# A change to a kernel

A Trainium2 kernel in raw Bass. Each change is traced through the code before it is run; then its result is given, and at the end why.

## The inputs

From the reference program:

~~~python
kernel_name = 'mk_metaformer_d1_conv_nchw128_r2_27ddea'
_drawn_inputs = setup_inputs
def setup_inputs(seed: int=0):
    np.random.seed(seed)
    _w = jnp.asarray
    def _rec_inputs():
        import jax
        import jax.numpy as jnp
        _gk = jax.random.key(seed)
        x = -7.109e-05 + 0.9999 * jax.random.normal(jax.random.fold_in(_gk, 1), (8, 64, 128, 128), jnp.float32)
        return x
    x = _rec_inputs()
    def _L0_conv_setup():
        import jax, jax.numpy as jnp
        import numpy as np
        C = 64
        GROUPS = 8
        EPS = 1e-05
        key = jax.random.key(seed)
        ks = jax.random.split(key, 7)
        x = jax.random.normal(ks[0], (8, C, 128, 128), dtype=jnp.float32)
        gn_w = jax.random.normal(ks[1], (C,), dtype=jnp.float32) * 0.02 + 1.0
        gn_b = jax.random.normal(ks[2], (C,), dtype=jnp.float32) * 0.02
        w1 = jax.random.normal(ks[3], (C, C), dtype=jnp.float32) * (1.0 / np.sqrt(C))
        b1 = jax.random.normal(ks[4], (C,), dtype=jnp.float32) * 0.02
        w2 = jax.random.normal(ks[5], (C, C), dtype=jnp.float32) * (1.0 / np.sqrt(C))
        b2 = jax.random.normal(ks[6], (C,), dtype=jnp.float32) * 0.02
        return {'x': x, 'gn_w': gn_w, 'gn_b': gn_b, 'w1': w1, 'b1': b1, 'w2': w2, 'b2': b2}
    _L0_conv_all = _L0_conv_setup()
    _L0_conv_in = {k: v for k, v in _L0_conv_all.items() if k in ('gn_w', 'gn_b', 'w1', 'b1', 'w2', 'b2')}
    del _L0_conv_all
    def _L0_ffn_setup():
        import jax, jax.numpy as jnp
        import numpy as np
        B, S, D, E, H, O, K = (256, 1024, 64, 32, 256, 64, 8)
        key = jax.random.key(seed)
        k0, k1, k2, k3 = jax.random.split(key, 4)
        x = jax.random.normal(k0, (B, S, D), dtype=jnp.float32)
        gate_w = jax.random.normal(k1, (E, D), dtype=jnp.float32) * (1.0 / np.sqrt(D))
        gate_b = jnp.zeros((E,), dtype=jnp.float32)
        weight1 = jax.random.uniform(k2, (E, D + 1, H), dtype=jnp.float32, minval=-1.0, maxval=1.0) * (1.0 / np.sqrt(D + 1))
        weight2 = jax.random.uniform(k3, (E, H + 1, O), dtype=jnp.float32, minval=-1.0, maxval=1.0) * (1.0 / np.sqrt(H + 1))
        return {'x': x, 'gate_w': gate_w, 'gate_b': gate_b, 'weight1': weight1, 'weight2': weight2}
    _L0_ffn_all = _L0_ffn_setup()
    _L0_ffn_in = {k: v for k, v in _L0_ffn_all.items() if k in ('gate_w', 'gate_b', 'weight1', 'weight2')}
    del _L0_ffn_all
    return {'x': x, 'L0_conv_gn_w': _L0_conv_in['gn_w'], 'L0_conv_gn_b': _L0_conv_in['gn_b'], 'L0_conv_w1': _L0_conv_in['w1'], 'L0_conv_b1': _L0_conv_in['b1'], 'L0_conv_w2': _L0_conv_in['w2'], 'L0_conv_b2': _L0_conv_in['b2'], 'L0_ffn_gate_w': _L0_ffn_in['gate_w'], 'L0_ffn_gate_b': _L0_ffn_in['gate_b'], 'L0_ffn_weight1': _L0_ffn_in['weight1'], 'L0_ffn_weight2': _L0_ffn_in['weight2']}
def setup_inputs(seed=0):
    import zlib
    import numpy as np
    out = dict(_drawn_inputs(seed))
    spreads = {'L0_ffn_gate_b': (0.0, 0.8)}
    factors = {'L0_conv_gn_w': 7.238,
     'L0_conv_gn_b': 8.0,
     'L0_conv_b1': 21.524,
     'L0_conv_b2': 5.331,
     'L0_ffn_gate_w': 8.0,
     'L0_ffn_weight1': 8.0,
     'L0_ffn_weight2': 8.0}
    for name, (base, spread) in spreads.items():
        noise = np.random.default_rng([zlib.crc32(name.encode()), seed]).standard_normal(out[name].shape)
        drawn = base * np.exp(spread * noise) if base else spread * noise
        out[name] = jnp.asarray(drawn.astype(out[name].dtype))
    for name, factor in factors.items():
        out[name] = (out[name] * factor).astype(out[name].dtype)
    return out
~~~

## The kernel

This version passes the check below. Parts that the changes do not touch are left out, as marked.

~~~python
from contextlib import ExitStack
import concourse.bass as bass
from concourse import mybir
F32 = mybir.dt.float32
F32R = mybir.dt.float32r
U32 = mybir.dt.uint32
ALU = mybir.AluOpType
ACT = mybir.ActivationFunctionType
AX = mybir.AxisListType
P = 128
C = 64
HALVES = 2
NB = 8
PIX = 128 * 128
HW = PIX // HALVES
CH = 512
SUB = 256
NCH = HW // CH
GRP = 4
NG = NCH // GRP
NE = 32
K = 8
HID = 256
EPS_C = 1e-6
EPS = 1e-5
GN_GROUP = 8
GATHERS = K * NE // P
ORDER = (0, 1, 5, 2, 3, 6, 4, 7)
SCATTERS = ((0, 0), (1, 0), (0, 1), (1, 1), (5, 0), (2, 0), (5, 1), (2, 1),
            (3, 0), (6, 0), (3, 1), (6, 1), (4, 0), (7, 0), (4, 1), (7, 1))
LOOPED = 5
def place(b):
    return (b % 2, b // 2) if b < LOOPED else (b - LOOPED + 2, 0)
PIECES = 4
PIECE = HW // 2 // PIECES
CAND = PIECES * K
MRG = 2 * CAND + PIECES
STEPS = NCH + 1
L_AT = {1: (0, 1), 2: (2, 3), 3: (4, 5), 8: (6, 7)}
C_AT = {s: tuple(range(GRP * (s - 4), GRP * (s - 3))) for s in range(4, 8)}
S_AT = {9: (0, 1), 10: (2, 3, 4, 5), 11: (6, 7, 8, 9), 12: (10, 11, 12, 13), 13: (14, 15)}
ADD_AT = {10: (0, 1), 11: (2, 3), 12: (4, 5), 13: (6, 7), 14: (8,), 15: (9,), 16: (10, 11)}
LATE_ADD_AT = {0: 12, 1: 13, 2: 14, 3: 15}
MAX_AT, FIND_AT, EXP_AT = {1: 0, 4: 1, 6: 2, 8: 3}, {2: 0, 5: 1, 7: 2, 10: 3}, {3: 0, 6: 1, 8: 2, 11: 3}
SUMX_AT = {0: (0, 1), 1: (2,), 2: (3,)}
PAIR_AT, NORM_AT = (10, 12, 14), (8, 9, 10)
MEAN_AT, RSTD_AT, GN_AT, MERGE_AT = 3, 8, 13, 11
NL, NSPREAD = 2 * PIECES, 2 * NCH
def spreads(s, p1, tl):
    def of(t):
        return ([("L", k) for k in L_AT.get(t, ())] if tl else []) + \
               ([("C", k) for k in C_AT.get(t, ())] + [("S", k) for k in S_AT.get(t, ())] if p1 else [])
    return of(s), sum(len(of(t)) for t in range(s))
def spread_pairs(it):
    if isinstance(it, int):
        return ((it + 1) * NSPREAD if it < 1 else
                2 * NSPREAD + (NL + NSPREAD) * min(it - 1, 6) + NL * max(it - 7, 0)) // 2
    return NSPREAD + (NL + NSPREAD) // 2 * (it - 1)
def chunk_of(s):
    return GRP * (s % GRP) + s // GRP
def spread_at(it, kind, k, p1, tl):
    every = [job for s in range(STEPS) for job in spreads(s, p1, tl)[0]]
    i = every.index((kind, k))
    return i % 2, spread_pairs(it) + i // 2 + 1
def mk_metaformer_kernel(nc, x, gn_w, gn_b, w1T, b1, w2T, b2, gateT, gate_b, e_w1, e_w2, *outs):
    ctx = ExitStack()
    with ctx:
        def sb(name, shape, dt=F32):
            return ctx.enter_context(nc.sbuf_tensor(name, shape, dt))
        def bank(name):
            return ctx.enter_context(nc.psum_tensor(name, [P, CH], F32))
        def sem(name):
            return ctx.enter_context(nc.semaphore(name))
# ... lines 74 to 96 left out
        esel = sb("esel", [P, NE])
        rep = sb("rep", [NE, P])
        iota = sb("iota", [NE, 4 * CAND])
        rowoff = sb("rowoff", [P, 1])
# ... lines 101 to 127 left out
        djunk = sb("djunk", [NE, 4 * PIECES])
        pv = sb("pv", [NE, 2 * K])
        pvm = sb("pvm", [P, 2 * GATHERS, 4])
        pvt = sb("pvt", [P, 2 * GATHERS])
# ... lines 132 to 137 left out
        def batches(ap):
            return ap.rearrange("p (b g c) -> p b g c", b=NB, g=GATHERS)
# ... lines 140 to 160 left out
        mrg_p = st1[0:NE, 0:4 * MRG]
        rep_p = st1[:, 300:300 + 2 * K]
        gn_p = st1[:, 340:342]
        gnb_p = st1[:, 344:345]
# ... lines 165 to 172 left out
        gn_steps, gnred_ready, gnps_done, gnv_ready = (sem(n) for n in ("gn_steps", "gnred_ready", "gnps_done", "gnv_ready"))
        gnln_done, gny_ready, gnbias_ready, w1n_ready = (sem(n) for n in ("gnln_done", "gny_ready", "gnbias_ready", "w1n_ready"))
        c_done, h_done, d_done, x1_done = (sem(n) for n in ("c_done", "h_done", "d_done", "x1_done"))
        e_done, lcopy_done, t_done, tok_done = (sem(n) for n in ("e_done", "lcopy_done", "t_done", "tok_done"))
# ... lines 177 to 180 left out
        top_ready, expl_done, mrg_done, bias_ready = (sem(n) for n in ("top_ready", "expl_done", "mrg_done", "bias_ready"))
        tval_done, pv_ready, rep_done, idx_ready = (sem(n) for n in ("tval_done", "pv_ready", "rep_done", "idx_ready"))
        rows_in = [sem("rows_in0"), sem("rows_in1")]
        scattered = [sem(f"scattered{i}") for i in range(len(outs))]
# ... lines 185 to 197 left out
        MEAN_STEPS, RSTD_STEPS, GN_STEPS, TAIL_STEPS = 1, 4, 7, 46
        def chunk(buf, s):
            j = chunk_of(s)
            return buf[:, CH * j:CH * (j + 1)]
        def piece(buf, i):
            return buf[:, PIECE * i:PIECE * (i + 1)]
        def used(eng, it, kind, k, p1, tl):
            bank, count = spread_at(it, kind, k, p1, tl)
            eng.wait_ge(bc_used[bank], count)
        def first(jobs):
            return len(jobs) // 2 if len(jobs) >= 4 else 0
        def wait(eng, s, value):
            if not isinstance(value, int) or value > 0:
                eng.wait_ge(s, value)
        def hold(eng, cell):
            eng.tensor_tensor(cell, second[:, 0:1], second[:, 0:1], ALU.mult)
        class Steps:
            def __init__(self, eng, s, base):
                self.eng, self.sem, self.base, self.n = eng, s, base, 0
            def __call__(self, ins):
                self.n += 1
                ins.then_inc(self.sem, 1)
                self.eng.wait_ge(self.sem, self.base + self.n)
        def newton(link, v, y, a, eps):
            link(nc.vector.scalar_tensor_tensor(out=a, in0=v, scalar=eps, in1=y, op0=ALU.add, op1=ALU.mult))
            link(nc.vector.scalar_tensor_tensor(out=a, in0=a, scalar=-0.5, in1=y, op0=ALU.mult, op1=ALU.mult))
# ... lines 224 to 226 left out
            def load(b, m, slot):
                for h in range(HALVES):
                    dst = xs[slot][C * h:C * h + C, :].rearrange("c (k q n) -> c k q n", k=GRP, q=NG)[:, :, m, :]
                    src = x_h[b, h, :, :, m, :] if isinstance(b, int) else \
                        x_h[bass.ds(b, 1), h, :, :, m, :].rearrange("a c m n -> (a c) m n")
                    sp.dma_start(dst, src).then_inc(x_in[m], 16)
# ... lines 233 to 235 left out
                for h in range(HALVES):
                    sp.dma_start(vecs[C * h:C * h + C, vec:vec + 1], src.rearrange("(c a) -> c a", a=1)).then_inc(w_in, 16)
            sp.dma_start(gate_bias[:], gate_b.rearrange("(e a) -> e a", a=1)).then_inc(w_in, 16)
            sp.wait_ge(const_d, 1)
            for h in range(HALVES):
                r = slice(C * h, C * h + C)
                sp.dma_start(w1bd[r, r], w1T).then_inc(w_in, 16)
                sp.dma_start(w2bd[r, r], w2T).then_inc(w_in, 16)
                sp.dma_start(gbd[r, NE * h:NE * h + NE], gateT).then_inc(w_in, 16)
            sp.wait_ge(sumx_done, 1)
            for m in range(NG):
                load(1, m, 1)
            def load_weights(part):
                e = slice(NE // 4 * part, NE // 4 * (part + 1))
                if part == 0:
                    sp.wait_ge(grp_done, 7 * NG)
                    sp.dma_start(eb2, e_w2[:, HID, :]).then_inc(ew_in, 16)
                sp.dma_start(ew1[:, e], e_w1[e].rearrange("e d n -> d e n")).then_inc(ew_in, 16)
                for k in range(2):
                    sp.dma_start(ew2[:, e, k, :], e_w2[e, k * P:(k + 1) * P, :].rearrange("e p o -> p e o")).then_inc(ew_in, 16)
            def iteration(it, par, loads, i=None):
                for s in range(NCH + 1):
                    if isinstance(it, int) and it == NB - 1 and s in (2, 5, 8, 11):
                        load_weights((s - 2) // 3)
                    if s < NCH:
                        sp.wait_ge(tok_done, it * NCH + s + 1)
                        if isinstance(it, int):
                            q, at = place(it)
                            dst = out_ts[q][at, chunk_of(s)]
                        else:
                            dst = out_ts[par][bass.ds(i + 1 - par, 1), chunk_of(s)].rearrange("a p h n -> (a p) h n")
                        sp.dma_start(dst, tok[s % 2][:].rearrange("p h t c -> p h (t c)")).then_inc(stored[s % 2], 16)
                    if loads and (s > GRP and s % GRP == 1 or s == NCH):
                        m = NG - 1 if s == NCH else s // GRP - 1
                        sp.wait_ge(grp_done, it * NG + m + 1)
                        load(it + 2, m, par)
            iteration(0, 0, True)
            with sp.Fori(0, 2) as i:
                iteration(2 * i + 1, 1, True, i)
                iteration(2 * i + 2, 0, True, i)
            iteration(5, 1, True)
            iteration(6, 0, False)
            iteration(7, 1, False)
        @block.tensor
        def _(pe):
            def sub_sum(dst, src, s, sub, start):
                c, q = s % GRP, 2 * (s // GRP) + sub
                col = CH * chunk_of(s) if src.shape[-1] == HW else CH * (s % GRP)
                return pe.matmul(dst[32 * c:32 * c + 32], stat_w[:, q, :], src[:, col + SUB * sub:col + SUB * sub + SUB],
                                 start=start, stop=True, skip_group_check=True)
            def sum_group(dst, src, m, first):
                for sub in range(2):
                    for c in range(GRP):
                        mm = sub_sum(dst, src, GRP * m + c, sub, first and m == 0 and sub == 0)
                return mm
            def spread_chunk(dst, stat, j):
                c = j // GRP
                for sub in range(2):
                    w = 2 * C * (2 * (j % GRP) + sub)
                    mm = pe.matmul(dst[:, SUB * sub:SUB * sub + SUB], spread[32 * c:32 * c + 32, w:w + 2 * C],
                                   stat[32 * c:32 * c + 32, :], start=True, stop=True)
                return mm
            def iteration(it, par, p1, p2, tl):
                b, n, t = it, it + 1, it - 1
                nxt = 1 - par
                def spread_stat(job, i, s):
                    kind, k = job
                    if kind == "L" and k == 0:
                        pe.wait_ge(rstd2_ready, t + 1)
                    if kind == "C" and k == 0:
                        pe.wait_ge(mean_ready, n + 1)
                        if not p2:
                            pe.wait_ge(const_v, 2)
                    if kind == "S" and k == 0:
                        pe.wait_ge(rstd_ready, n + 1)
                    wait(pe, bc_used[i % 2], spread_pairs(it) + i // 2)
                    if kind == "L":
                        for h in range(2):
                            j = 2 * k + h
                            c, w = j // GRP, 4 * C * (j % GRP)
                            mm = pe.matmul(bc[i % 2][:, SUB * h:SUB * h + SUB], spread[32 * c:32 * c + 32, w:w + 4 * C:2],
                                           rstd2_s[32 * c:32 * c + 32, :], start=True, stop=True)
                    else:
                        mm = spread_chunk(bc[i % 2], mean_s if kind == "C" else rstd_s, chunk_of(k))
                    mm.then_inc(bc_filled[i % 2], 1)
                def conv1(b, par, s):
                    if s == 0:
                        pe.wait_ge(w1n_ready, 2 * (b + 1))
                    wait(pe, h_done, NCH * b + s)
                    pe.matmul(pc[:], w1n[par][:], chunk(us[par], s), start=True, stop=True).then_inc(c_done, 1)
                def conv2(s):
                    pe.wait_ge(h_done, NCH * b + s + 1)
                    wait(pe, x1_done, NCH * b + s)
                    pe.matmul(pd[:], w2bd[:], hid[s % 2][:], start=True, stop=True).then_inc(d_done, 1)
                def logits_and_tokens(s):
                    pe.wait_ge(x1_done, NCH * b + s + 1)
                    wait(pe, lcopy_done, NCH * b + s)
                    col = CH * chunk_of(s)
                    for slot in range(2):
                        mm = pe.matmul(lgp[C * slot:C * slot + C], gcen[:],
                                       xs[par][:, col + SUB * slot:col + SUB * slot + SUB], start=True, stop=True)
                    mm.then_inc(e_done, 1)
                    wait(pe, tok_done, NCH * b + s)
                    for k in range(4):
                        mm = pe.transpose(pt[:, P * k:P * k + P], xs[par][:, col + k:col + CH:4], ident[:])
                    mm.then_inc(t_done, 1)
                for s in range(STEPS):
                    jobs, before = spreads(s, p1, tl)
                    jobs = [(job, before + i, s) for i, job in enumerate(jobs)]
                    if p2 and s + 1 < NCH:
                        conv1(b, par, s + 1)
                    for job in jobs[:first(jobs)]:
                        spread_stat(*job)
                    if p2 and s >= 1:
                        logits_and_tokens(s - 1)
                    if p2 and not p1 and s in PAIR_AT:
                        spread_pixels(PAIR_AT.index(s))
                    if not p1 and not p2 and s == 4:
                        pe.wait_ge(ew_in, 16 * 13)
                        pe.wait_ge(tok_done, NCH * NB)
                        for par in range(2):
                            mm = pe.matmul(pt[C * par:C * par + C, 0:NE], eb2, ident[0:NE, 0:NE], start=True, stop=True)
                        mm.then_inc(pex_done, 1)
                        pe.wait_ge(z_ready, 1)
                        pe.wait_ge(h_done, NCH * NB)
                        pool_rows(0, 6)
                    if p2 and s < NCH:
                        conv2(s)
                    if p1 and s == GN_AT + 1:
                        pe.wait_ge(gnred_ready, 2 * (n + 1))
                        if not p2:
                            pe.wait_ge(const_p, 2)
                            pe.wait_ge(w_in, 16 * 15)
                        pe.matmul(gn_p, gsel[:], gs[:], start=True, stop=True).then_inc(gnps_done, 1)
                    if tl and s == MERGE_AT + 1:
                        pe.wait_ge(top_ready, PIECES * (t + 1))
                        pe.wait_ge(expl_done, PIECES * (t + 1))
                        if p1:
                            pe.wait_ge(rstd_ready, n + 1)
                        for r in range(4):
                            mm = pe.matmul(mrg_p[:, MRG * r:MRG * r + MRG], ident[:, NE * r:NE * r + NE], cnd[:],
                                           start=True, stop=True)
                        mm.then_inc(mrg_done, 1)
                    for job in jobs[first(jobs):]:
                        spread_stat(*job)
                    if p1 and s - 1 in C_AT:
                        m = s - 1 - min(C_AT)
                        pe.wait_ge(sqc_done, NCH * n + GRP * (m + 1))
                        sum_group(st1[:, SUB:2 * SUB], sqc[:].rearrange("p g n -> p (g n)"), m, True).then_inc(sumsq_done, 1)
                    if p2 and s >= GRP and s % GRP == 0:
                        if s == GRP and tl:
                            pe.wait_ge(var2_ready, t + 1)
                        sum_group(st2[:, 0:SUB], xs[par][:], s // GRP - 1, True)
                    if p1 and s == GN_AT + 3:
                        pe.wait_ge(gnbias_ready, n + 1)
                        pe.matmul(gnb_p, w1bd[:], gt[:, 7:8], start=True, stop=True).then_inc(gnps_done, 1)
                    if tl and s == STEPS - 1:
                        pe.wait_ge(pv_ready, t + 1)
                        pe.matmul(rep_p, rep[:], pv[:], start=True, stop=True).then_inc(rep_done, 1)
                    if p1 and s == NCH:
                        conv1(n, nxt, 0)
                    if p2 and (s > GRP and s % GRP == 1 or s == NCH):
                        m = NG - 1 if s == NCH else s // GRP - 1
                        pe.wait_ge(sqx_done, NCH * b + GRP * (m + 1))
                        sum_group(st2[:, SUB:2 * SUB], sqx[:].rearrange("p g n -> p (g n)"), m, False).then_inc(grp_done, 1)
                    if p1 and s in SUMX_AT:
                        if s == 0:
                            wait(pe, w1n_ready, 2 * n)
                            if tl and (not isinstance(it, int) or it > 1):
                                wait(pe, idx_ready, t)
                        for m in SUMX_AT[s]:
                            pe.wait_ge(x_in[m], 32 * (n + 1))
                            mm = sum_group(st1[:, 0:SUB], xs[nxt][:], m, True)
                        if m == NG - 1:
                            mm.then_inc(sumx_done, 1)
            def pool_rows(b0, b1):
                for b in range(b0, b1):
                    for g in range(GATHERS):
                        mm = pe.matmul(pc[0:C, NE * b:NE * b + NE], zs[:, b, g, :], esel[:],
                                       start=(g == 0), stop=(g == GATHERS - 1))
                mm.then_inc(pool_done, 1)
            def spread_pixels(p):
                pe.wait_ge(diag_ready, p + 1)
                wait(pe, eq_ready, p - 1)
                pe.matmul(bc[p % 2][:], ones[:], diags[p], start=True, stop=True).then_inc(pxr_done, 1)
            pe.wait_ge(const_v, 1)
            iteration(-1, 1, True, False, False)
            pe.wait_ge(w_in, 16 * 15)
            pe.matmul(pe_b[:, 0:C], cen[:], gbd[:], start=True, stop=True).then_inc(const_t, 1)
            pe.wait_ge(const_v, 3)
            iteration(0, 0, True, True, False)
            with pe.Fori(0, 3) as i:
                iteration(2 * i + 1, 1, True, True, True)
                iteration(2 * i + 2, 0, True, True, True)
            iteration(7, 1, False, True, True)
            iteration(8, 0, False, False, True)
            spread_pixels(3)
            pe.wait_ge(z_ready, 2)
            pool_rows(6, NB)
            pe.wait_ge(pooled_ready, 1)
            for e in range(NE):
                grp, slot = e // 4, e % 4
                mm = pe.matmul(h_banks[grp // 2][32 * slot:32 * slot + 32, HID * (grp % 2):HID * (grp % 2) + HID],
                               pool_f[:, NB * e:NB * e + 32], ew1[:, e, :], start=True, stop=True, skip_group_check=True)
                if e % 8 == 7:
                    mm.then_inc(l1_done, 1)
            for i in range(4):
                pe.wait_ge(gelu_done, i + 1)
                if i == 3:
                    pe.wait_ge(eq_ready, 4)
                for k in range(4):
                    mm = pe.transpose(t_banks[i][:, P * k:P * k + P], hg[:, CH * i + P * k:CH * i + P * k + P], ident[:])
                mm.then_inc(t2_done, 1)
            for e in range(0, NE, 2):
                if e % 8 == 0:
                    pe.wait_ge(ht_ready, e // 8 + 1)
                for k in range(2):
                    for par in range(2):
                        col = 32 * (2 * (e // 4) + k) + NB * ((e + par) % 4)
                        mm = pe.matmul(pd[C * par:C * par + C, NB * (e // 2):NB * (e // 2) + NB], ew2[:, e + par, k, :],
                                       ht[:, col:col + NB], start=(k == 0), stop=(k == 1), skip_group_check=True)
            mm.then_inc(l2_done, 1)
            pe.wait_ge(eo_ready, 1)
            def expert_rows(half):
                for i, b in enumerate(ORDER[4 * half:4 * half + 4]):
                    mm = pe.matmul((pe_b, pd)[half][:, C * i:C * i + C], eot[:, P * b:P * b + P], id2[:], start=True, stop=True)
                mm.then_inc(ob_done, 1)
            def add_rows(i):
                b = ORDER[i]
                pe.wait_ge(z_done, i + 1)
                wait(pe, row_ready, i - 1)
                for g in range(GATHERS):
                    col = GATHERS * C * (i // 2) + C * g
                    for f in range(GATHERS):
                        mm = pe.matmul(add_banks[i % 2][:, col:col + C], eq[:, b, f, P * g:P * g + P], zc[:, b, f, :],
                                       start=(f == 0), stop=(f == GATHERS - 1))
                mm.then_inc(add_done, 1)
            pe.wait_ge(eq_ready, 4)
            expert_rows(0)
            for i in range(NB):
                if i == 2:
                    expert_rows(1)
                add_rows(i)
        @block.scalar
        def _(act):
            def rsqrt_start(v, ln, y, eps, ln_done, y_ready, count):
                nc.scalar.activation(ln, v, ACT.Ln, bias=eps).then_inc(ln_done, 1)
                act.wait_ge(ln_done, count)
                nc.scalar.activation(y, ln, ACT.Exp, scale=-0.5).then_inc(y_ready, 1)
            def token_rsqrt(part, b0, b1):
                act.wait_ge(rvar_ready, part + 1)
                n = slice(GATHERS * b0, GATHERS * b1)
                rsqrt_start(tr[:, 1, n], tr[:, 3, n], tr[:, 2, n], 0.0, rln_done, ry_ready, part + 1)
            def iteration(it, par, p1, p2, tl):
                b, n, t = it, it + 1, it - 1
                nxt = 1 - par
                def relu(b, par, s):
                    act.wait_ge(c_done, NCH * b + s + 1)
                    wait(act, d_done, NCH * b + s - 1)
                    if s == 0:
                        act.wait_ge(w1n_ready, 2 * (b + 1))
                    nc.scalar.activation(hid[s % 2][:], pc[:], ACT.Relu, bias=b1n[:, par:par + 1]).then_inc(h_done, 1)
                def square_xc(k):
                    used(act, it, "C", k, p1, tl)
                    wait(act, sumsq_done, NG * n + k // GRP)
                    nc.scalar.activation(sqc[:, k % GRP, :], chunk(us[nxt], k), ACT.Square).then_inc(sqc_done, 1)
                def square_u(k):
                    used(act, it, "S", k, p1, tl)
                    wait(act, usq_done, NCH * n + k - 1)
                    if k == 0:
                        wait(act, gnred_ready, 2 * n)
                    nc.scalar.activation(junk[:, k % 2, :], chunk(us[nxt], k), ACT.Square,
                                         accum_out=gsq[:, k:k + 1]).then_inc(usq_done, 1)
                for s in range(STEPS):
                    def squares(at, late):
                        ks = C_AT.get(at, S_AT.get(at, ())) if p1 else ()
                        for k in ks[len(ks) // 2:] if late else ks[:len(ks) // 2]:
                            (square_xc if at in C_AT else square_u)(k)
# ... lines 514 to 543 left out
                    if tl and s == MERGE_AT + 2:
                        act.wait_ge(bias_ready, t + 1)
                        nc.scalar.activation(tval[:], fval[:], ACT.Exp, bias=gbm[:, 1:2]).then_inc(tval_done, 1)
                        nc.scalar.activation(dexp[:], cval[:, 0:4 * CAND:K], ACT.Exp, bias=gbm[:, 1:2]).then_inc(tval_done, 1)
                    if p1 and s == GN_AT + 2:
                        act.wait_ge(gnv_ready, n + 1)
                        rsqrt_start(gt[:, 3:4], gt[:, 8:9], gt[:, 4:5], 0.0, gnln_done, gny_ready, n + 1)
# ... lines 551 to 566 left out
        def _(dve):
            def iteration(it, par, p1, p2, tl):
# ... lines 569 to 571 left out
                def pix(i):
                    return cnd[:, CAND + K * i:CAND + K * (i + 1)]
# ... lines 574 to 588 left out
                for s in range(STEPS):
# ... lines 590 to 597 left out
                    if p1 and s == RSTD_AT + 1:
# ... lines 599 to 603 left out
                        nc.vector.scalar_tensor_tensor(out=rstd_s[:], in0=hi[:].bitcast(F32), scalar=second[:], in1=tb[:],
                                                       op0=ALU.mult, op1=ALU.add).then_inc(rstd_ready, 1)
                    if p1 and s == GN_AT + 1:
                        dve.wait_ge(usq_done, NCH * (n + 1))
                        nc.vector.tensor_reduce(gs[:, 1:2], gsq[:], AX.X, ALU.add).then_inc(gnred_ready, 1)
                    if p1 and s == GN_AT + 2:
                        link = Steps(dve, gn_steps, GN_STEPS * n)
                        dve.wait_ge(gnps_done, 2 * n + 1)
# ... lines 612 to 617 left out
                        dve.wait_ge(msq_done, t + 1)
                        tail(nc.vector.scalar_tensor_tensor(out=v2[:], in0=st2[:, SUB:2 * SUB], scalar=EPS, in1=ta[:],
                                                            op0=ALU.add, op1=ALU.subtract))
                        nc.vector.tensor_scalar(v2[:], v2[:], EPS, None, ALU.max).then_inc(var2_ready, 1)
                    for job in jobs[:first(jobs)]:
                        use_spread(*job)
                    if p2 and s < NCH:
                        dve.wait_ge(d_done, NCH * b + s + 1)
                        dve.wait_ge(s_done, NCH * b + s + 1)
                        xc = chunk(xs[par], s)
                        nc.vector.scalar_tensor_tensor(out=xc, in0=pd[:], scalar=vecs[:, 3:4], in1=xc,
                                                       op0=ALU.add, op1=ALU.add).then_inc(x1_done, 1)
                    for job in jobs[first(jobs):]:
                        use_spread(*job)
                    if tl and s == 0:
                        dve.wait_ge(y2_ready, t + 1)
                        newton(tail, v2[:], y2[:], tb[:], 0.0)
                        tail(nc.vector.scalar_tensor_tensor(out=tb[:], in0=tb[:], scalar=1.5, in1=y2[:], op0=ALU.add, op1=ALU.mult))
                        tail(nc.vector.tensor_copy(hi[:], tb[:]))
                        nc.vector.scalar_tensor_tensor(out=rstd2_s[:], in0=hi[:].bitcast(F32), scalar=second[:], in1=tb[:],
                                                       op0=ALU.mult, op1=ALU.add).then_inc(rstd2_ready, 1)
                    if tl and s in MAX_AT:
                        i = MAX_AT[s]
                        for k in (2 * i, 2 * i + 1):
                            used(dve, it, "L", k, p1, tl)
                        hold(dve, spare[:, 0:1])
                        tail(nc.vector.max(cnd[:, K * i:K * i + K], piece(lg[nxt], i)))
                    if tl and s in FIND_AT:
                        i = FIND_AT[s]
                        hold(dve, spare[:, 0:1])
                        tail(nc.vector.max_index(top_i[:], cnd[:, K * i:K * i + K], piece(lg[nxt], i)))
                        tail(nc.vector.tensor_scalar(nmax[:, i:i + 1], cnd[:, K * i:K * i + 1], -1.0, None, ALU.mult))
                        tail(nc.vector.tensor_scalar(top_hi[:], top_i[:], 0xFFFFFF00, None, ALU.bitwise_and))
                        tail(nc.vector.scalar_tensor_tensor(out=pix(i), in0=top_i[:], scalar=rowoff[:], in1=top_hi[:],
                                                            op0=ALU.add, op1=ALU.add))
                        nc.vector.tensor_scalar(pix(i), pix(i), float(2 * PIECE * i), None, ALU.add).then_inc(top_ready, 1)
                    if p2 and not p1 and s == 0:
                        nc.vector.tensor_copy(idx_all[:, LOOPED:LOOPED + 1, :], px_all[:, LOOPED:LOOPED + 1, :]).then_inc(late_ready, 1)
                    if p2 and not p1 and s == 2:
                        nc.vector.memset(ones[:], 1.0)
                    if tl and s == MERGE_AT + 1:
                        dve.wait_ge(mrg_done, t + 1)
                        m4 = mrg_p.rearrange("e (r k) -> e r k", r=4)
                        tail(nc.vector.tensor_copy(cpix[:].rearrange("e (r k) -> e r k", r=4), m4[:, :, CAND:2 * CAND]))
                        tail(nc.vector.tensor_copy(csum[:].rearrange("e (r k) -> e r k", r=4), m4[:, :, 2 * CAND:]))
                        tail(nc.vector.tensor_copy(cval[:].rearrange("e (r k) -> e r k", r=4), m4[:, :, 0:CAND]))
                        hold(dve, spare[:, 0:1])
                        tail(nc.vector.max(fval[:], cval[:]))
                        hold(dve, spare[:, 0:1])
                        tail(nc.vector.max_index(fpos[:], fval[:], cval[:]))
                        tail(nc.vector.tensor_tensor(gbm[:, 0:1], fval[:, 0:1], gate_bias[:], ALU.add))
                        nc.vector.tensor_tensor(gbm[:, 1:2], gate_bias[:], gbm[:, 0:1], ALU.subtract).then_inc(bias_ready, 1)
                        tail(nc.vector.tensor_copy(fposf[:], fpos[:]))
                    def pixels(half):
                        ks = slice(K // 2 * half, K // 2 * (half + 1))
                        onehot = onehots[p1]
                        shape = [NE, K // 2, 4 * CAND]
                        tail(nc.vector.tensor_tensor(onehot, iota[:].unsqueeze(1).broadcast_to(shape),
                                                     fposf[:, ks].unsqueeze(2).broadcast_to(shape), ALU.is_equal))
                        tail(nc.vector.tensor_tensor(onehot, onehot, cpix[:].unsqueeze(1).broadcast_to(shape), ALU.mult))
                        tail(nc.vector.tensor_reduce(pv[:, ks], onehot, AX.X, ALU.add))
                    if p2 and not p1 and s in NORM_AT:
                        token_norm(0, 0, 6, (NORM_AT.index(s),))
                    if p2 and not p1 and s in PAIR_AT:
                        equal_pixels(PAIR_AT.index(s))
                    if p2 and not p1 and s + 1 in PAIR_AT:
                        diagonals(PAIR_AT.index(s + 1))
                    if not p1 and not p2 and s == 0:
                        lns(nc.vector.tensor_tensor(id2[:], ident[:, 0:C], ident[:, C:P], ALU.add))
                    if not p1 and not p2 and s == 8:
                        dve.wait_ge(pex_done, 1)
                        nc.vector.tensor_copy(eb2t, pt[:, 0:NE]).then_inc(ebias_ready, 1)
                        dve.wait_ge(ebias_ready, 1)
                    if p1 and s == GN_AT:
                        for k in (NCH - 2, NCH - 1):
                            used(dve, it, "S", k, p1, tl)
                        nc.vector.tensor_reduce(gs[:, 0:1], gsum[:], AX.X, ALU.add).then_inc(gnred_ready, 1)
                    if p1 and s == GN_AT + 2:
                        dve.wait_ge(gny_ready, n + 1)
                        newton(link, gt[:, 3:4], gt[:, 4:5], gt[:, 5:6], 0.0)
                        link(nc.vector.scalar_tensor_tensor(out=gt[:, 5:6], in0=gt[:, 5:6], scalar=1.5, in1=gt[:, 4:5],
                                                            op0=ALU.add, op1=ALU.mult))
                        link(nc.vector.tensor_tensor(gt[:, 6:7], vecs[:, 0:1], gt[:, 5:6], ALU.mult))
                        nc.vector.scalar_tensor_tensor(out=gt[:, 7:8], in0=gt[:, 0:1], scalar=gt[:, 6:7], in1=vecs[:, 1:2],
                                                       op0=ALU.mult, op1=ALU.subtract).then_inc(gnbias_ready, 1)
                        nc.vector.tensor_scalar(w1n[nxt][:], w1bd[:], gt[:, 6:7], None, ALU.mult).then_inc(w1n_ready, 1)
                        assert link.n == GN_STEPS, link.n
                    if tl and s == GN_AT:
                        pixels(0)
                    if tl and s == GN_AT + 1:
                        pixels(1)
                    if tl and s == GN_AT + 2:
                        dve.wait_ge(tval_done, 2 * (t + 1))
                        tail(nc.vector.tensor_tensor_reduce(djunk[:], dexp[:], csum[:], 1.0, 0.0, ALU.mult, ALU.add, gbm[:, 2:3]))
                        tail(nc.vector.reciprocal(gbm[:, 3:4], gbm[:, 2:3]))
                    if tl and s == GN_AT + 2:
                        nc.vector.tensor_scalar(pv[:, K:2 * K], tval[:], gbm[:, 3:4], None, ALU.mult).then_inc(pv_ready, 1)
                    if p1 and s == GN_AT + 3:
                        if tl:
                            dve.wait_ge(rep_done, t + 1)
                        dve.wait_ge(gnps_done, 2 * n + 2)
                        nc.vector.tensor_tensor(b1n[:, nxt:nxt + 1], vecs[:, 2:3], gnb_p, ALU.subtract).then_inc(w1n_ready, 1)
                    if tl and s == STEPS - 1:
                        dve.wait_ge(rep_done, t + 1)
                        tail(nc.vector.tensor_tensor(pvm[:], kmask[:].unsqueeze(1).broadcast_to([P, 2 * GATHERS, 4]),
                                                     rep_p.rearrange("p (a k) -> p a k", k=4), ALU.mult))
                        tail(nc.vector.tensor_reduce(pvt[:], pvm[:], AX.X, ALU.add))
                        tail(nc.vector.tensor_scalar(idxf[:], pvt[:, 0:GATHERS], 0.0 if isinstance(it, int) else offs[:],
                                                     None, ALU.add))
                        at = slice(t, t + 1) if isinstance(t, int) else bass.ds(t, 1)
                        tail(nc.vector.tensor_copy(idx_all[:, at, :], idxf[:].unsqueeze(1)))
                        tail(nc.vector.tensor_copy(px_all[:, at, :], pvt[:, 0:GATHERS].unsqueeze(1)))
                        tail(nc.vector.tensor_copy(tv_all[:, at, :], pvt[:, GATHERS:].unsqueeze(1)))
                        nc.vector.tensor_scalar(offs[:], offs[:], float(PIX * (1 - par)), None, ALU.add).then_inc(idx_ready, 1)
                        assert tail.n == TAIL_STEPS, tail.n
            lns = Steps(dve, ln_steps, 0)
            def token_norm(part, b0, b1, stages=(0, 1, 2)):
                n0, n1 = GATHERS * b0, GATHERS * b1
                shape = [P, n1 - n0, C]
                r = rows_all.rearrange("p b g c -> p (b g) c")[:, n0:n1]
                zz = zs.rearrange("p b g c -> p (b g) c")[:, n0:n1]
                q = zsq[part][:, 0:(n1 - n0) * C].rearrange("p (n c) -> p n c", c=C)
                mean, var, y, a, rs, ws = (tr[:, i, n0:n1] for i in range(6))
                if 0 in stages:
                    dve.wait_ge(rows_in[part], 16 * GATHERS * (b1 - b0))
                    lns(nc.vector.tensor_reduce(mean, r, AX.X, ALU.add))
                    lns(nc.vector.tensor_scalar(mean, mean, 1.0 / C, None, ALU.mult))
                    lns(nc.vector.tensor_tensor(zz, r, mean.unsqueeze(2).broadcast_to(shape), ALU.subtract))
                if 1 in stages:
                    lns(nc.vector.tensor_tensor(q, zz, zz, ALU.mult))
                    lns(nc.vector.tensor_reduce(var, q, AX.X, ALU.add))
                    nc.vector.tensor_scalar(var, var, 1.0 / C, EPS, ALU.mult, ALU.add).then_inc(rvar_ready, 1)
                if 2 in stages:
                    dve.wait_ge(ry_ready, part + 1)
                    newton(lns, var, y, a, 0.0)
                    lns(nc.vector.scalar_tensor_tensor(out=rs, in0=a, scalar=1.5, in1=y, op0=ALU.add, op1=ALU.mult))
                    lns(nc.vector.tensor_tensor(ws, rs, tv_all[:, b0:b1].rearrange("p b g -> p (b g)"), ALU.mult))
                    nc.vector.tensor_tensor(zz, zz, ws.unsqueeze(2).broadcast_to(shape), ALU.mult).then_inc(z_ready, 1)
            def diagonals(p):
                pairs = px_all[:, 2 * p:2 * p + 2, :].rearrange("p b g -> p (b g)")
                shape = [P, 2 * GATHERS, P]
                nc.vector.tensor_tensor(diags[p].rearrange("p (n i) -> p n i", i=P), ident[:].unsqueeze(1).broadcast_to(shape),
                                        pairs.unsqueeze(2).broadcast_to(shape), ALU.mult).then_inc(diag_ready, 1)
            def equal_pixels(p):
                dve.wait_ge(pxr_done, p + 1)
                for i, b in enumerate((2 * p, 2 * p + 1)):
                    for f in range(GATHERS):
                        ins = nc.vector.tensor_scalar(eq[:, b, f, :], bc[p % 2][:, SUB * i:SUB * i + SUB],
                                                      px_all[:, b, f:f + 1], None, ALU.is_equal)
                ins.then_inc(eq_ready, 1)
                dve.wait_ge(eq_ready, p + 1)
            cv = Steps(dve, const_steps, 0)
            nc.vector.memset(w1bd[:], 0.0)
            nc.vector.memset(w2bd[:], 0.0)
            cv(nc.vector.memset(gbd[:], 0.0))
            nc.vector.memset(gt[:, 0:10], 0.0).then_inc(const_d, 1)
            for r in range(4):
                nc.vector.memset(rowoff[32 * r:32 * r + 32, :], float(SUB * (r // 2) + HW * (r % 2)))
            nc.vector.memset(offs[:], 0.0)
            nc.vector.memset(gt[:, 10:11], EPS_C)
            cv(nc.vector.memset(stat_w[:], 0.0))
            sw = stat_w[:].rearrange("p q m -> p (q m)")
            for h in range(HALVES):
                for d in range(2):
                    ins = nc.vector.memset(sw[C * h:C * h + C, h + 16 * d:h + 16 * d + 34 * 7 + 1:34], 1.0 / C)
            ins.then_inc(const_v, 1)
            dve.wait_ge(const_p, 1)
            for q in range(4):
                r = slice(32 * q, 32 * q + 32)
                lo, up = (ident[r, 32 * q + 16 * i:32 * q + 16 * (i + 1)] for i in range(2))
                nc.vector.tensor_tensor(tb[r, 0:16], lo, up, ALU.add)
                cv(nc.vector.tensor_reduce(tb[r, 16:17], up, AX.X, ALU.add))
            nc.vector.tensor_copy(spread[:].rearrange("p (r y) -> p r y", y=C), tb[:, 0:16].unsqueeze(2).broadcast_to([P, 16, C]))
            nc.vector.tensor_scalar(second[:], tb[:, 16:17], -1.0, None, ALU.mult)
            nc.vector.tensor_copy(rep[:].rearrange("e (k f) -> e k f", k=4),
                                  ident[0:NE, 0:NE].unsqueeze(1).broadcast_to([NE, 4, NE]))
            nc.vector.tensor_reduce(kmask[:], ident[:].rearrange("p (k e) -> p k e", k=4), AX.X, ALU.add)
            cv(nc.vector.tensor_reduce(esel[:], ident[:].rearrange("p (k e) -> p e k", k=4), AX.X, ALU.add))
            cv(nc.vector.memset(cen[:], 0.0))
# ... lines 797 to 829 left out
            def contributions(half):
                dve.wait_ge(ob_done, half + 1)
                shape = [P, GATHERS, C]
                for i, b in enumerate(ORDER[4 * half:4 * half + 4]):
                    nc.vector.tensor_tensor(zc[:, b], (pe_b, pd)[half][:, C * i:C * i + C].unsqueeze(1).broadcast_to(shape),
                                            tv_all[:, b].unsqueeze(2).broadcast_to(shape), ALU.mult).then_inc(z_done, 1)
            def result_rows(i):
                dve.wait_ge(add_done, i + 1)
                rv = rows_all[:, ORDER[i]].rearrange("p g c -> p (g c)")
                col = GATHERS * C * (i // 2)
                nc.vector.tensor_tensor(rv, rv, add_banks[i % 2][:, col:col + GATHERS * C], ALU.add).then_inc(row_ready, 1)
# ... lines 841 to 846 left out
        def _(pool):
# ... lines 848 to 862 left out
            def gather(b):
                last = max(b, LOOPED - 1)
                for q in range(2):
                    pool.wait_ge(stored[q], 16 * (NCH // 2) * (last + 1))
                pool.wait_ge(idx_ready, last + 1)
                pool.wait_ge(late_ready, 1)
                for g in range(GATHERS):
                    nc.gpsimd.indirect_dma_start(
                        rows_all[:, b, g, :], None, out_rows[place(b)[0]],
                        bass.IndirectOffsetOnAxis(ap=idx_all[:, b, g:g + 1], axis=0)).then_inc(rows_in[b >= 6], 16)
            def iteration(it, par, p1, p2, tl):
                b, n, t = it, it + 1, it - 1
                nxt = 1 - par
                for s in range(STEPS):
                    if p2 and not p1 and 1 <= s <= 6:
                        gather(s - 1)
# ... lines 879 to 883 left out
                    if p2 and s in LATE_ADD_AT:
                        k = LATE_ADD_AT[s]
                        pool.wait_ge(w1n_ready, 2 * (b + 1))
                        nc.gpsimd.tensor_tensor(chunk(xs[par], k), chunk(xs[par], k), chunk(us[par], k),
                                                ALU.add).then_inc(s_done, 1)
# ... lines 889 to 919 left out
def kernel(x, L0_conv_gn_w, L0_conv_gn_b, L0_conv_w1, L0_conv_b1, L0_conv_w2, L0_conv_b2,
# ... lines 921 to 934 left out
    for name, a in ins.items():
        a = np.ascontiguousarray(a)
        arrays[f"in_{name}"] = a
        args.append(nc.dram_tensor(f"in_{name}", a.shape, mybir.dt.from_np(a.dtype), kind="ExternalInput").ap())
    places = [place(b) for b in range(NB)]
    names = [f"out_rows{q}" for q in range(max(q for q, _ in places) + 1)]
    for q, name in enumerate(names):
        count = sum(p[0] == q for p in places)
        args.append(nc.dram_tensor(name, (count, PIX, C), F32, kind="ExternalOutput").ap())
# ... lines 944 to 948 left out
~~~

## The check

Each version is built for the chip and then run in the instruction-level simulator with its race detector on. The run must end, and the outputs must be finite and agree with the reference within bounds. A version can fail by a data race, a semaphore race, a deadlock, NaN or inf, wrong values, a read of memory that it has not written, or a refusal by the build. The simulator fills memory that was never written with NaN and refuses most reads of bytes that still belong to an earlier tile.

## Change 1, to the kernel above

~~~diff
--- before.py
+++ after.py
@@ -320,7 +320,7 @@
                     mm.then_inc(bc_filled[i % 2], 1)
                 def conv1(b, par, s):
                     if s == 0:
-                        pe.wait_ge(w1n_ready, 2 * (b + 1))
+                        pe.wait_ge(w1n_ready, 2 * b + 1)
                     wait(pe, h_done, NCH * b + s)
                     pe.matmul(pc[:], w1n[par][:], chunk(us[par], s), start=True, stop=True).then_inc(c_done, 1)
                 def conv2(s):
@@ -389,15 +389,15 @@
                     if p1 and s == GN_AT + 3:
                         pe.wait_ge(gnbias_ready, n + 1)
                         pe.matmul(gnb_p, w1bd[:], gt[:, 7:8], start=True, stop=True).then_inc(gnps_done, 1)
-                    if tl and s == STEPS - 1:
-                        pe.wait_ge(pv_ready, t + 1)
-                        pe.matmul(rep_p, rep[:], pv[:], start=True, stop=True).then_inc(rep_done, 1)
                     if p1 and s == NCH:
                         conv1(n, nxt, 0)
                     if p2 and (s > GRP and s % GRP == 1 or s == NCH):
                         m = NG - 1 if s == NCH else s // GRP - 1
                         pe.wait_ge(sqx_done, NCH * b + GRP * (m + 1))
                         sum_group(st2[:, SUB:2 * SUB], sqx[:].rearrange("p g n -> p (g n)"), m, False).then_inc(grp_done, 1)
+                    if tl and s == STEPS - 1:
+                        pe.wait_ge(pv_ready, t + 1)
+                        pe.matmul(rep_p, rep[:], pv[:], start=True, stop=True).then_inc(rep_done, 1)
                     if p1 and s in SUMX_AT:
                         if s == 0:
                             wait(pe, w1n_ready, 2 * n)
@@ -702,11 +702,10 @@
                                                        op0=ALU.mult, op1=ALU.subtract).then_inc(gnbias_ready, 1)
                         nc.vector.tensor_scalar(w1n[nxt][:], w1bd[:], gt[:, 6:7], None, ALU.mult).then_inc(w1n_ready, 1)
                         assert link.n == GN_STEPS, link.n
-                    if tl and s == GN_AT:
+                    if tl and s == GN_AT + 1:
                         pixels(0)
-                    if tl and s == GN_AT + 1:
+                    if tl and s == GN_AT + 2:
                         pixels(1)
-                    if tl and s == GN_AT + 2:
                         dve.wait_ge(tval_done, 2 * (t + 1))
                         tail(nc.vector.tensor_tensor_reduce(djunk[:], dexp[:], csum[:], 1.0, 0.0, ALU.mult, ALU.add, gbm[:, 2:3]))
                         tail(nc.vector.reciprocal(gbm[:, 3:4], gbm[:, 2:3]))
~~~

### Trace

1. The diff, hunk by hunk.
   - Hunk 1: in `conv1`, the PE wait at s == 0 drops from `w1n_ready >= 2*(b+1)` to `2*b+1`. It touches `w1n[par]`, `us[par]`, `pc`.
   - Hunk 2: on PE, the `rep_p` matmul (bank st1, columns 300..315) moves behind `conv1(n, nxt, 0)` and behind the `sqx` `sum_group` with `grp_done`, at s = 16.
   - Hunk 3: on DVE, `pixels(0)` moves from s=13 to s=14 and `pixels(1)` from s=14 to s=15, just ahead of the `tval_done` block.

2. Increments of `w1n_ready` per image n: the `tensor_scalar(w1n[nxt]...)` at s = GN_AT+2 = 15, and `b1n[:, nxt]` at GN_AT+3 = 16. Both are DVE instructions. Image 0 (it=-1) gives 1 then 2; image n gives 2n+1 then 2n+2. `conv1(n, nxt, 0)` reads `w1n[nxt]`, complete at 2n+1. Can the value 2n+1 come from another increment? The b1n increment of image n follows w1n's in DVE order. It needs `gnps_done >= 2n+2`, whose matmul needs `gnbias_ready >= n+1`, but nothing waits on the w1n write itself; DVE executes in FIFO order.

3. Could the b1n increment land before the w1n one? Both are on strict FIFO VectorE, w1n issued earlier. These two compute increments on one semaphore are in order, so 2n+1 means w1n written. Image n-1 had to reach 2n earlier, in the same order.

4. Does anything else in conv1 need b1n? `pc` is written by the matmul; b1n is read by ScalarE `relu`, which still waits `2*(b+1)`. `us[par]` chunk 0 has been written by the C job (s=4) and rewritten by the S job (s=9), and the link to PE runs through gsum, gn_p, gnbias, w1n. Program order on DVE puts the C writes before w1n. The earlier WAR on `pc`: `wait(pe, h_done, NCH*b + 0)` covers all relu reads of the prior image. The previous bound also covered the gnb read of st1; is it now lost to a later PE write into st1?

5. b1n reads `gnb_p` = st1[:,344:345] on DVE at s=16. PE writes to bank st1 after gnb: formerly conv1 waited 2(n+1), so later work followed the b1n read. Now `rep_p` (st1) on PE comes after conv1 with only `pv_ready >= t+1`. pv_ready is incremented at DVE s=15, before the b1n read. DVE's s=16 b1n op has `if tl: dve.wait_ge(rep_done, t + 1)`, so b1n waits until rep_p is finished: with tl, the order is gnb matmul, rep matmul, then b1n read. That orders the DVE read after the PE write in the same bank.

6. This exposes why hunk 1 exists: with rep after conv1, had conv1 waited 2(n+1), PE would wait for b1n, which waits for rep_done, which PE issues later: a cycle. With 2n+1, conv1 needs only the s=15 w1n write. So does the s=15 path reach there? Its order on DVE: gnps_done 2n+1 (PE s=14), gny_ready, newton, w1n, then pixels(1), tval_done, pv_ready. PE at s=16: gnb needs gnbias_ready (s=15). No cycle.

7. The second moved neighbour: the sqx `sum_group`, m=3, waits `sqx_done >= 16(b+1)`. The squares of xs depend on `x1_done`, produced by DVE at s ≤ 15. Would the engine that makes them block first on something after b1n? Iteration's lines are partly left out. `relu(n,...,0)`, which needs 2(n+1), may lie at ACT s=16 or its successor; if the last sqx squares wait for b1n, then with b1n waiting for rep_done and rep for sqx there is a cycle.

8. What do printed lines show? relu takes `(b, par, s)` parameters like conv1, so it is likely called as `relu(n, nxt, 0)` at s == NCH. Chunk 15's x1 is finished at DVE s=15. The call order there lies in lines left out, so it is not settled.

9. The next st1 write: SUMX at s=0 of the next iteration waits `w1n_ready >= 2n`, where n is the new image, hence the previous b1n. And `idx_ready >= t` covers rep_p's read when it > 1; for it=1, tl starts there with no earlier rep. At s=16, bank st1 is otherwise untouched.

10. pixels: `pv[:, ks]` and `onehot`, `cpix`, `fposf` are written at s=12 (MERGE_AT+1). pixels(0) at 14, pixels(1) at 15 still precede `pv_ready`, whose instruction follows `tail` waits. TAIL_STEPS = 46 is unchanged in count, and each wait uses its running number. `onehots[p1]` storage is left out: does it alias something later used? In the p1 case a scratch region such as sqc or junk could be shared with ACT.

11. junk and square_u: S jobs run at s=9..13, with the late half at 13 or 14. At the old places 13/14 an alias would be no safer than at 14/15; s=15/16 adds next-iteration reuse, yet `pv_ready` → rep → b1n still gates. For p1 False, diags/spread_pixels at 10, 12, 14: `diagonals` at s=9, 11, 13 and pixel work at 14 in the same DVE order. PE's `spread_pixels(2)` at s=14 reads diags[2]; `equal_pixels(2)` at DVE s=14 waits `pxr_done >= 3` and precedes pixels(0) in code, so an alias would be read out already.

12. Weighing. Semaphore counts, st1 ordering and pixel order close; the riskiest access is rep_p beside the gnb read, closed by `dve.wait_ge(rep_done, t + 1)`. The residue is a possible cycle through sqx, on unseen lines. The paired edit of conv1's bound fits the moved rep, so a pass is forecast, with deadlock the main alternative.

Verdict before the run: it passes the check (chance of passing: 69 in 100).

### Result

The version passed the check.

## Why change 1 passed

A near version deadlocked:

~~~text
DeadlockException: Deadlock detected!
simulate(): machine quiescent with 6 timeline(s) still parked — deadlock:
  Core 0: PE waits for DVE, DVE waits for PE.
  The program has branches, so an instruction said to be still to come may never run.
  Core 0: PE is stuck at I-1884 (EventSemaphore, just before kernel.py:325): w1n_ready (Sem131) is 5 and must be >= 6. DVE I-5127 (TensorScalarPtr, kernel.py:703) adds 1 on each pass of its loop, and DVE is stuck in that loop at I-5154; 3 more instructions would add to it.
[cut]
~~~

From that version to this one:

~~~diff
--- before.py
+++ after.py
@@ -321,5 +321,5 @@
                 def conv1(b, par, s):
                     if s == 0:
-                        pe.wait_ge(w1n_ready, 2 * (b + 1))
+                        pe.wait_ge(w1n_ready, 2 * b + 1)
                     wait(pe, h_done, NCH * b + s)
                     pe.matmul(pc[:], w1n[par][:], chunk(us[par], s), start=True, stop=True).then_inc(c_done, 1)
~~~

Moving the `rep_p` matmul behind `conv1(n, nxt, 0)` could have closed a cycle at s = 16. `b1n` gives the second `w1n_ready` increment of each image, and where `tl` holds DVE first runs `dve.wait_ge(rep_done, t + 1)`. PE now issues the matmul that raises `rep_done` only after `conv1`. The line that keeps this right is `pe.wait_ge(w1n_ready, 2 * b + 1)`: `conv1` needs only the `w1n` write, which DVE issues at s = 15 before that wait. Its matmul reads `w1n[par]`, not `b1n`.

The near version kept `2 * (b + 1)`. Its message has PE stuck with `w1n_ready` at 5 and needing 6, which is image 2: `conv1(2, ...)` inside `iteration(1, ...)`, the first iteration with `tl`. The five increments are two each for images 0 and 1, and `w1n` of image 2. DVE is stuck too; likely at the `rep_done` wait, since the cut message does not print that line. PE waits for `b1n`, DVE for the matmul that PE has not reached.

The deciding rule comes from the code: each engine's waits stand in its instruction order. Relu still waits for `2 * (b + 1)` before using `b1n`.

On a chip. No chip run of this version is shown, and a pass in the simulator leaves that open.

The trace in hindsight. The forecast was right. Step 6 decided it: it named the cycle that the near version's message shows and why 2n+1 breaks it. Step 4 says "Program order on DVE puts the C writes before w1n"; the printed lines place the spread jobs by `use_spread`, whose body is left out, so this rested on an unseen line. Steps 7 and 8 left open a cycle through `sqx_done`, resting on left-out lines; the pass shows that this cycle does not occur in the simulator. Steps 10 and 11 guessed at an `onehots` alias; the run reported no race there. Step 10 is false in part: it has `pv[:, ks]` and `onehot` written at s = 12, but the printed `pixels` writes both itself, now at s = 14 and 15; of the four names only `cpix` and `fposf` are written at s = 12. The forecast did not rest on that slip.

To carry over. When a matmul moves behind a wait on the same engine, check whether the semaphore's last increment itself depends on that matmul, and whether the wait's consumer needs only an earlier increment.
